# A change to a kernel

A Trainium2 kernel in raw Bass for eight cores. Each change is traced through the code before it is run; then its result is given, and at the end why.

## The inputs

From the reference program:

~~~python
kernel_name = 'mk_prb_d1_jaxref_1024_d7de15'
~~~

The reference program's inputs, by name, type and shape, before any split over the cores:

~~~text
L0_attn_x: float32 [4, 4096, 1024]
L0_attn_Wq: float32 [1024, 1024]
L0_attn_bq: float32 [1024]
L0_attn_Wk: float32 [1024, 1024]
L0_attn_bk: float32 [1024]
L0_attn_Wv: float32 [1024, 1024]
L0_attn_bv: float32 [1024]
L0_attn_Wo: float32 [1024, 1024]
L0_attn_bo: float32 [1024]
L0_attn_W1: float32 [1024, 4096]
L0_attn_b1: float32 [4096]
L0_attn_W2: float32 [4096, 1024]
L0_attn_b2: float32 [1024]
L0_attn_g1: float32 [1024]
L0_attn_beta1: float32 [1024]
L0_attn_g2: float32 [1024]
L0_attn_beta2: float32 [1024]
L0_ffn_W1: float32 [8, 1024, 4096]
L0_ffn_b1: float32 [8, 4096]
L0_ffn_W2: float32 [8, 4096, 1024]
L0_ffn_b2: float32 [8, 1024]
~~~

## The kernel

This version passes the check below. Parts that the changes do not touch are left out, as marked.

~~~python
import numpy as np
import concourse.bass as bass
import concourse.mybir as mybir
from concourse.bass_utils import run_bass_kernel_spmd
F32 = mybir.dt.float32
BF16 = mybir.dt.bfloat16
I32 = mybir.dt.int32
U32 = mybir.dt.uint32
AF = mybir.ActivationFunctionType
OP = mybir.AluOpType
AXX = mybir.AxisListType.X
D = 1024
KC = 8
NPAIR = 8
# ... lines 15 to 17 left out
NGOWN = 16
# ... lines 19 to 25 left out
KB = 1024
BIG, SMALL, NBIG, NSMALL = 512, 256, 4, 3
PAR_ROWS = NBIG * BIG + NSMALL * SMALL
SLOT_ROWS = 2 * PAR_ROWS
NSLOT = 2 * (NBIG + NSMALL)
def large(par, i):
    return par * PAR_ROWS + i * BIG, 4
def small(par, i):
    return par * PAR_ROWS + NBIG * BIG + i * SMALL, 2
SLOTS = [large(0, 0), large(0, 1), large(0, 2), small(0, 0),
# ... lines 36 to 42 left out
W_ROWS = NEXP * 16 * 128
# ... lines 44 to 63 left out
class Mem:
# ... lines 65 to 74 left out
    def dram(self):
# ... lines 76 to 89 left out
        self.bq_pp = dt("bq_pp", [128, KC])
        self.bv_pp = dt("bv_pp", [128, KC])
# ... lines 92 to 97 left out
        self.e2_c = dt("e2_c", [16, NPAIR * 128])
# ... lines 99 to 104 left out
    def sb(self, name, shape, dtype, off, end):
        per = int(np.prod(shape[1:])) * mybir.dt.size(dtype)
        assert off % 32 == 0 and off + per <= end, (name, off, per, end)
        assert self.base + off + per <= SBUF_TOP, (name, off, per)
        return self.nc.alloc_sbuf_tensor_at(name, list(shape), dtype, offset=self.base + off)
    def sbuf(self):
        sb = self.sb
        self.ring = sb("ring", [128, NU * 2048], BF16, 0, 128 * KB)
        self.wk_sb = sb("wk_sb", [128, KC * D], BF16, 0, 16 * KB)
        self.wv_sb = sb("wv_sb", [128, KC * D], BF16, 16 * KB, 32 * KB)
        self.xt = [sb(f"xt{i}", [128, D], F32, (32 + 4 * i) * KB, 56 * KB) for i in range(6)]
        self.kmax = [sb(f"kmax{i}", [128, D], F32, (56 + 4 * i) * KB, 64 * KB) for i in range(2)]
        at = (96, 100, 104, 108, 88, 92)
        self.xr = [sb(f"xr{i}", [128, D], F32, at[i] * KB, (at[i] + 4) * KB) for i in range(NXR)]
        self.row1 = sb("row1", [128, 3 * D], F32, 112 * KB, 124 * KB)
        self.lnb = [sb(f"lnb{i}", [128, D], BF16, (124 + 2 * i) * KB, 128 * KB) for i in range(2)]
        self.xntm = sb("xntm", [128, NGOWN * D], BF16, 64 * KB, 96 * KB)
        self.xo = [sb(f"xo{i}", [128, D], BF16, (96 + 2 * i) * KB, 104 * KB) for i in range(4)]
        self.xoT = [sb(f"xoT{i}", [128, D], BF16, (104 + 2 * i) * KB, 108 * KB) for i in range(2)]
        self.ktm = [sb(f"ktm{i}", [128, D], BF16, (108 + 2 * i) * KB, 112 * KB) for i in range(2)]
        self.vtm = [sb(f"vtm{i}", [128, D], BF16, (112 + 2 * i) * KB, 116 * KB) for i in range(2)]
        self.ksum = sb("ksum", [128, D], F32, 116 * KB, 120 * KB)
        self.hf = sb("hf", [128, FFC * 1024], BF16, 64 * KB, 128 * KB)
        self.q_sb = [sb(f"q_sb{i}", [128, KC * 512], BF16, (128 + 8 * i) * KB, 160 * KB)
                     for i in range(4)]
        self.he = sb("he", [128, FFC * BIG], BF16, 128 * KB, 160 * KB)
        self.rt = [sb(f"rt{i}", [128, D], F32, (128 + 4 * i) * KB, 160 * KB) for i in range(8)]
        self.wq_sb = sb("wq_sb", [128, KC * D], BF16, 160 * KB, 176 * KB)
        self.g_sb = sb("g_sb", [128, NPAIR * D], BF16, 160 * KB, 176 * KB)
# ... lines 134 to 140 stand in the diff
        self.ye = [sb(f"ye{i}", [128, 4 * 512], F32, (184 + 8 * i) * KB, 200 * KB)
                   for i in range(2)]
        self.b2s = sb("b2s", [128, D], F32, 200 * KB, 204 * KB)
        self.c_bf = [sb("c_bf0", [128, 4 * D], BF16, 160 * KB, 168 * KB),
                     sb("c_bf1", [128, 4 * D], BF16, 176 * KB, 184 * KB)]
        self.b2_row = sb("b2_row", [128, D], F32, 168 * KB, 172 * KB)
        self.g2_row = sb("g2_row", [128, D], F32, 172 * KB, 176 * KB)
        self.be2_row = sb("be2_row", [128, D], F32, 200 * KB, 204 * KB)
        at = (184, 188, 192, 196, 160, 164, 176, 180)
        self.xa = [sb(f"xa{i}", [128, D], F32, at[i] * KB, (at[i] + 4) * KB) for i in range(8)]
        r = 120 * KB
        e = 128 * KB
        self.cmp = sb("cmp", [128, 752], F32, r, e)
        self.t9 = sb("t9", [128, 144], F32, r + 3008, e)
        self.oh = sb("oh", [128, 128], BF16, r + 3584, e)
        self.rk = sb("rk", [128, 256], F32, r + 3840, e)
        self.pa = sb("pa", [128, 128], F32, r + 4864, e)
        self.pb = sb("pb", [128, 128], F32, r + 5376, e)
        self.hu = sb("hu", [128, 64], F32, r + 5888, e)
# ... lines 160 to 162 left out
        s = 192 * KB
        e = 204 * KB
        self.e2_sb = sb("e2_sb", [16, NPAIR * 128], BF16, s, e)
        self.m_sb = sb("m_sb", [128, NPAIR * 128], BF16, s + 2048, e)
# ... lines 167 to 170 left out
        self.ksbd = sb("ksbd", [128, NPAIR * 16], BF16, s + 11264, e)
        self.ones_f = sb("ones_f", [128, 128], F32, s + 11520, e)
        s = 204 * KB
# ... lines 174 to 177 left out
        self.bq_sb = sb("bq_sb", [128, KC], F32, s + 928, e)
        self.bv_sb = sb("bv_sb", [128, KC], F32, s + 960, e)
# ... lines 180 to 185 left out
        self.nmr = sb("nmr", [128, NGOWN], F32, s + 1888, e)
        self.xn01 = sb("xn01", [128, 2 * NGOWN], F32, s + 1952, e)
        self.pos = sb("pos", [128, 2 * NGOWN], I32, s + 2080, e)
# ... lines 189 to 194 left out
        self.lnv = sb("lnv", [128, 16], F32, s + 3712, e)
        self.lnr0 = sb("lnr0", [128, 16], F32, s + 3776, e)
        self.lnt = sb("lnt", [128, 16], F32, s + 3840, e)
        self.lnr = sb("lnr", [128, 16], F32, s + 3904, e)
    def sems(self):
        al = self.nc.alloc_semaphore
        self.dve_own = al("dve_own")
# ... lines 202 to 204 left out
        self.wk_in = al("wk_in")
# ... lines 206 to 214 left out
        self.xn_rdy = al("xn_rdy")
# ... lines 216 to 233 left out
        self.g_mm = al("g_mm")
# ... lines 235 to 249 left out
        self.l1_v = al("l1_v")
        self.l1_r0 = al("l1_r0")
# ... lines 252 to 256 left out
        self.c_st = [al("c_st0"), al("c_st1")]
# ... lines 258 to 284 left out
NQ = 4 * KC
NBLK = 16
# ... lines 287 to 293 left out
def ffn_unit_free(m, j):
    hb, u = divmod(j, 32)
    if u < 16:
        return m.fh_mm, hb * 64 + 4 * u + 4
    half, v = divmod(u - 16, 8)
    return m.fy_mm, hb * FFN_Y + half * 16 + 8 + v + 1
def moe_unit_in(m, s, u):
    return m.w_in[u], 16 * (s + 1)
def ffn_unit_in(m, j):
    return m.w_in[j % FFN_RING], 16 * (NSLOT + j // FFN_RING + 1)
def q_chunks(g):
    tt, i = g // 4 - 1, g % 4
    if tt < 0 or tt > 3 or i == 3:
        return []
    return [tt * KC + n for n in range(3 * i, min(3 * i + 3, KC))]
def xr_in(m, blk):
    s = blk % NXR
    return m.x_in[s], 16 * ((NG - s + NXR - 1) // NXR + blk // NXR + 1)
def xa_at(blk):
# ... lines 313 to 318 stand in the diff
    return buf.rearrange("p (k t) -> p k t", t=width)[:, :, first:first + 128]
def gpsimd_unit(m, g, bound, s, u):
    if s:
        g.wait_ge(*moe_unit_free(m, s - 1, u))
    c = s * 16 + u % 16
    g.indirect_dma_start(
        out=ring_at(m, u), out_offset=None, in_=m.ew1u if u < 16 else m.ew2u,
        in_offset=bass.IndirectOffsetOnAxis(ap=m.idx[:, c:c + 1].bitcast(U32), axis=0),
        bounds_check=bound, oob_is_err=False).then_inc(m.w_in[u], 16)
def gpsimd_ffn_unit(m, g, j):
    if j < FFN_RING:
        g.wait_ge(*moe_unit_free(m, NSLOT - 1, j))
    else:
        g.wait_ge(*ffn_unit_free(m, j - FFN_RING))
    u = j % 32
    src = m.f1u if u < 16 else m.f2u
    g.dma_start(out=ring_at(m, j % FFN_RING),
                in_=src[(u % 16) * 128:(u % 16 + 1) * 128, :]).then_inc(m.w_in[j % FFN_RING], 16)
def gpsimd_b1(m, g, s):
    if s >= 2:
        g.wait_ge(m.eh_rl, (s - 1) * FFC)
    g.indirect_dma_start(
        out=m.b1s[s % 2][:], out_offset=None, in_=m.eb1_pp,
        in_offset=bass.IndirectOffsetOnAxis(ap=m.idb[:, s:s + 1].bitcast(U32), axis=0)
    ).then_inc(m.b1_in[s % 2], 16)
def gpsimd_b2(m, g, s):
    if s:
# ... lines 346 to 351 stand in the diff
    ).then_inc(m.b2_in, 16)
def gpsimd_ksum(m, g, i):
    g.wait_ge(m.k_rdy, i + 1)
    if i == 0:
        g.tensor_copy(m.ksum[:], m.ktm[0][:]).then_inc(m.ks_acc, 1)
    else:
        g.wait_ge(m.ks_acc, i)
        g.tensor_add(m.ksum[:], m.ksum[:], m.ktm[i % 2][:]).then_inc(m.ks_acc, 1)
WQ_AT = 0
WO_AT = 20
SCATTER_AT = 22
def gpsimd_scatter(m, g, c):
    i = c % NGOWN
    g.indirect_dma_start(
        out=m.xslot,
        out_offset=bass.IndirectOffsetOnAxis(ap=m.pos[:, c:c + 1].bitcast(U32), axis=0),
        in_=m.xntm[:, i * D:(i + 1) * D], in_offset=None).then_inc(m.scat, 16)
def gpsimd_gather(m, g, blk, par):
    s, n = xa_at(blk)
    c = par * NGOWN + blk
# ... lines 372 to 382 left out
    g.tensor_add(m.xa[s][:], m.xa[s][:], m.be2_row[:]).then_inc(m.xa_b, 1)
def gpsimd_rb(m, g, blk):
    g.wait_ge(m.r_in[blk % 8], 16 * (blk // 8 + 1))
    if blk == 0:
        g.wait_ge(m.row2_in, 16 * 3)
    r = m.rt[blk % 8]
    g.tensor_add(r[:], r[:], m.b2_row[:]).then_inc(m.r_b, 1)
def gpsimd_program(m, g):
    bound = g.to_reg(W_ROWS - 1)
    g.dma_start(out=m.ident[:], in_=m.ident_c).then_inc(m.id_in, 16)
    for src, dst, sem in ((m.wk, m.wk_sb, m.wk_in), (m.wv, m.wv_sb, m.wv_in)):
        for k in range(KC):
            g.dma_start(out=dst[:, k * D:(k + 1) * D],
                        in_=src[k * 128:(k + 1) * 128, :]).then_inc(sem, 16)
        if src is m.wk:
            g.dma_start(out=m.bk_sb[:], in_=m.bk_row).then_inc(m.wk_in, 16)
            g.dma_start(out=m.onesrow[:], in_=m.ones_c[0:1, :]).then_inc(m.wk_in, 16)
    g.dma_start(out=m.e2_sb[:], in_=m.e2_c).then_inc(m.rk_in, 16)
    g.dma_start(out=m.tri[:], in_=m.tri_c).then_inc(m.rk_in, 16)
# ... lines 402 to 409 stand in the diff
            k = i - WO_AT
            g.wait_ge(m.q_mm, NQ)
            g.wait_ge(m.v_mm, NGOWN)
            g.dma_start(out=m.wo_sb[:, k * D:(k + 1) * D],
                        in_=m.wo[k * 128:(k + 1) * 128, :]).then_inc(m.wo_in, 16)
        if i == SCATTER_AT:
            g.wait_ge(m.pos_rdy, 1)
            g.wait_ge(m.zfill, 16 * 11)
        if SCATTER_AT <= i < SCATTER_AT + 8:
            for j in range(4):
                gpsimd_scatter(m, g, 4 * (i - SCATTER_AT) + j)
    g.wait_ge(m.v_mm, NG)
    for u in range(8):
        gpsimd_unit(m, g, bound, 0, u)
    g.wait_ge(m.row1_in, 16)
    g.wait_ge(m.m_rdy, 1)
    for blk in range(NBLK):
# ... lines 427 to 436 stand in the diff
    for k in range(NXR):
        g.wait_ge(m.l1_st[k], 16 * ((NBLK - k + NXR - 1) // NXR))
    for u in range(22, 31):
# ... lines 440 to 450 stand in the diff
    for hb in range(2):
        for u in range(32):
            j = hb * 32 + u + FFN_RING
            if j < N_FFN_U:
                gpsimd_ffn_unit(m, g, j)
            if u < 8:
                gpsimd_rb(m, g, hb * 8 + u)
            if 8 <= u < 12:
                gpsimd_gather(m, g, hb * 8 + u - 8, 0)
                if u > 8:
                    gpsimd_gather(m, g, hb * 8 + u - 9, 1)
                if u > 9:
                    gpsimd_xb(m, g, hb * 8 + u - 10)
        gpsimd_gather(m, g, hb * 8 + 3, 1)
        gpsimd_xb(m, g, hb * 8 + 2)
        gpsimd_xb(m, g, hb * 8 + 3)
        for b in range(4, 8):
            gpsimd_gather(m, g, hb * 8 + b, 0)
# ... lines 469 to 472 left out
        gpsimd_xb(m, g, hb * 8 + 7)
def sync_x(m, y, g):
    s = g % 6
    if g >= 6:
        y.wait_ge(m.xn_rdy, g - 5)
    y.dma_start(out=m.xt[s][:], in_=m.xs[g * 128:(g + 1) * 128, :]).then_inc(m.x_in[s], 16)
def sync_slot_x(m, y, s):
    row, nb = SLOTS[s]
    if s >= 1:
        y.wait_ge(m.xsl_tr, blocks_before(s))
    y.dma_start(out=m.xsl[:, 0:nb * D].rearrange("p (b d) -> p b d", d=D),
                in_=m.xslot[row:row + nb * 128, :].rearrange("(b p) d -> p b d", p=128)
                ).then_inc(m.xsl_in, 16)
def sync_program(m, y):
    sync_x(m, y, 0)
    sync_x(m, y, 1)
    y.dma_start(out=m.cv[:], in_=m.cv_c).then_inc(m.sp_c, 16)
    y.dma_start(out=m.bq_sb[:], in_=m.bq_pp).then_inc(m.sp_c, 16)
# ... lines 491 to 498 stand in the diff
            y.wait_ge(m.zt_rdy, 1)
            y.dma_start(out=m.xslot[i * 512:(i + 1) * 512, :]
                        .rearrange("(b p) d -> p b d", p=128),
                        in_=m.zt[:].unsqueeze(1).to_broadcast([128, 4, D])
                        ).then_inc(m.zfill, 16)
    y.wait_ge(m.kv_mm, NG)
    y.wait_ge(m.ks_acc, NG)
    y.wait_ge(m.xn_tr, NG)
    y.wait_ge(m.scat, 16 * 2 * NGOWN)
    for blk in range(4):
        sync_xr(m, y, blk)
    y.wait_ge(m.m_rdy, 1)
    y.dma_start(out=m.row1[:], in_=m.rows1).then_inc(m.row1_in, 16)
    sync_xr(m, y, 4)
# ... lines 513 to 529 stand in the diff
            y.wait_ge(m.eh_mm, (NSLOT - 1) * FFC)
            y.wait_ge(m.xsl_tr, blocks_before(NSLOT))
            sync_c(m, y, 0)
        row, nb = SLOTS[s]
        for half in range(2):
            y.wait_ge(m.ey_cp, 2 * s + half + 1)
            y.dma_start(out=m.yslot[row:row + nb * 128, half * 512:(half + 1) * 512]
                        .rearrange("(b p) d -> p b d", p=128),
                        in_=m.ye[half][:, 0:nb * 512].rearrange("p (b d) -> p b d", d=512)
                        ).then_inc(m.ye_st[half], 16)
    y.dma_start(out=m.b2_row[:], in_=m.rows2[:, 0:D]).then_inc(m.row2_in, 16)
    y.dma_start(out=m.g2_row[:], in_=m.rows2[:, D:2 * D]).then_inc(m.row2_in, 16)
    y.dma_start(out=m.be2_row[:], in_=m.rows2[:, 2 * D:3 * D]).then_inc(m.row2_in, 16)
    for blk in range(8):
        y.dma_start(out=m.rt[blk][:],
                    in_=m.x1d[blk * 128:(blk + 1) * 128, :]).then_inc(m.r_in[blk], 16)
    for half in range(2):
        y.wait_ge(m.ye_st[half], 16 * NSLOT)
    for blk in range(4):
# ... lines 549 to 551 left out
    for blk in range(4, 12):
# ... lines 553 to 560 left out
    for blk in range(12, NBLK):
        sync_xa(m, y, blk)
    for blk in range(8, NBLK):
# ... lines 564 to 577 left out
def sync_cT_store(m, y, i):
    y.wait_ge(m.l1_T, i + 1)
    tt, b = divmod(i, 4)
    y.dma_start(out=m.cT[tt * 128:(tt + 1) * 128, b * D:(b + 1) * D],
                in_=m.cst[i % 2][:]).then_inc(m.c_st[i % 2], 16)
# ... lines 583 to 594 left out
def xn_lhs(m, k, g):
    if g < NGOWN:
# ... lines 597 to 599 left out
def tensor_xn_T(m, t, bk, g):
    src = m.xntm[:, g * D:(g + 1) * D] if g < NGOWN else m.xo[g % 4][:]
    t.wait_ge(m.xn_rdy, g + 1)
    bk.claim(t, 4)
    for k in range(KC):
        ins = t.transpose(m.psb[4][:, k * 128:(k + 1) * 128], src[:, k * 128:(k + 1) * 128],
                          m.ident[:])
    ins.then_inc(m.xn_tr, 1)
    bk.emptied(4, m.xT_rdy, g + 1)
def tensor_q(m, t, bk, i):
    tt, n = divmod(i, KC)
    if i == 0:
        t.wait_ge(m.wq_in, 16 * KC)
    bk.claim(t, 7)
    for k in range(KC):
        ins = t.matmul(m.ps[7][:], m.wq_sb[:, k * D + n * 128:k * D + (n + 1) * 128],
                       m.xnT[tt % 2][:, k * 512:(k + 1) * 512],
                       start=(k == 0), stop=(k == KC - 1))
    ins.then_inc(m.q_mm, 1)
    bk.emptied(7, m.q_exp, i + 1)
def tensor_kv(m, t, g):
    t.wait_ge(m.k_rdy, g + 1)
    t.wait_ge(m.v_cp, g + 1)
    for p in range(NPAIR):
        sl = slice(p * 128, (p + 1) * 128)
        ins = t.matmul(m.ps[5 + p // 4][:, (p % 4) * 128:(p % 4 + 1) * 128],
# ... lines 626 to 632 stand in the diff
    t.wait_ge(m.zt_rdy, 1)
    for b in (5, 6):
        t.matmul(ps[b][:], m.zt[:, 0:128], m.zt[:, 0:512], start=True, stop=False)
    tensor_xn_T(m, t, bk, 0)
    for g in range(NG):
        if g + 1 < NG:
            tensor_xn_T(m, t, bk, g + 1)
        t.wait_ge(m.xT_rdy, g + 1)
        if g == 0:
            t.wait_ge(m.wk_in, 16 * (KC + 2))
        for hh in range(2):
            bk.claim(t, hh)
        for k in range(KC):
            for hh in range(2):
                t.matmul(ps[hh][:], xn_lhs(m, k, g),
                         m.wk_sb[:, k * D + hh * 512:k * D + (hh + 1) * 512],
                         start=(k == 0), stop=False)
        for hh in range(2):
            ins = t.matmul(ps[hh][:], m.onesrow[:], m.bk_sb[0:1, hh * 512:(hh + 1) * 512],
# ... lines 652 to 657 left out
        if g == 0:
            t.wait_ge(m.wv_in, 16 * KC)
        for hh in range(2):
            bk.claim(t, 2 + hh)
        for k in range(KC):
            for hh in range(2):
                ins = t.matmul(ps[2 + hh][:], xn_lhs(m, k, g),
                               m.wv_sb[:, k * D + hh * 512:k * D + (hh + 1) * 512],
                               start=(k == 0), stop=(k == KC - 1))
# ... lines 667 to 675 left out
        if g == RANK_AT:
# ... lines 677 to 685 left out
def tensor_ksum(m, t, bk):
# ... lines 687 to 695 left out
    for p in range(NPAIR):
# ... lines 697 to 702 left out
def tensor_g(m, t, bk):
    t.wait_ge(m.wo_in, 16 * KC)
    for i in range(2 * NPAIR):
# ... lines 706 to 708 left out
        t.matmul(m.ps[b][:], m.m_sb[:, p * 128:(p + 1) * 128],
                 m.wo_sb[:, p * D + hh * 512:p * D + (hh + 1) * 512],
                 start=True, stop=True).then_inc(m.g_mm, 1)
        bk.emptied(b, m.g_cpa if hh else m.g_cp, p + 1)
def tensor_den(m, t, bk, tt):
# ... lines 714 to 718 left out
    for p in range(NPAIR):
        ins = t.matmul(m.ps[b][0:16, :], m.ksbd[:, p * 16:(p + 1) * 16],
                       m.q_sb[tt][:, p * 512:(p + 1) * 512], start=(p == 0), stop=(p == NPAIR - 1))
    ins.then_inc(m.den_mm, 1)
    bk.emptied(b, m.den_inv, tt + 1)
def tensor_zb(m, t, bk, i):
    tt, p = divmod(i, NPAIR)
# ... lines 726 to 731 left out
def tensor_attn(m, t, bk, i):
    tt, blk = divmod(i, 4)
    q = m.q_sb[tt]
    t.wait_ge(m.qz, (tt + 1) * NPAIR)
    if i == 0:
        t.wait_ge(m.g_cp, NPAIR)
        t.wait_ge(m.g_cpa, NPAIR)
    pb = 4 + 2 * (i % 2)
    for hh in range(2):
        bk.claim(t, pb + hh)
        for p in range(NPAIR):
            ins = t.matmul(m.ps[pb + hh][:], q[:, p * 512 + blk * 128:p * 512 + (blk + 1) * 128],
                           m.g_sb[:, p * D + hh * 512:p * D + (hh + 1) * 512],
                           start=(p == 0), stop=(p == NPAIR - 1))
        bk.emptied(pb + hh, m.l1_add, i + 1)
    ins.then_inc(m.at_mm, 1)
def tensor_l1_T(m, t, bk, i):
    b = 2 + i % 2
    t.wait_ge(m.l1_bf, i + 1)
    bk.claim(t, b)
    for k in range(KC):
        ins = t.transpose(m.psb[b][:, k * 128:(k + 1) * 128],
                          m.lnb[i % 2][:, k * 128:(k + 1) * 128], m.ident[:])
    ins.then_inc(m.l1_tr, 1)
    bk.emptied(b, m.l1_T, i + 1)
def tensor_attention(m, t, bk):
    for tt in range(4):
        tensor_den(m, t, bk, tt)
    tensor_g(m, t, bk)
    for i in range(NPAIR):
        tensor_zb(m, t, bk, i)
    for i in range(NBLK):
        tensor_attn(m, t, bk, i)
# ... lines 765 to 772 stand in the diff
    bk.claim(t, b)
    for k in range(KC):
        ins = t.transpose(m.psb[b][:, k * 128:(k + 1) * 128],
                          m.xsl[:, blk * D + k * 128:blk * D + (k + 1) * 128], m.ident[:])
    ins.then_inc(m.xsl_tr, 1)
    bk.emptied(b, m.xsl_T, blocks_before(s) + blk + 1)
def tensor_expert(m, t, bk, s):
# ... lines 780 to 786 stand in the diff
    t.wait_ge(m.xsl_T, blocks_before(s + 1))
    for n in range(FFC):
        u = n // 2
        if n % 2 == 0:
            t.wait_ge(*moe_unit_in(m, s, u))
        b = hset[n % 4]
        bk.claim(t, b)
        wt = ring_at(m, u)
        for k in range(KC):
            o = (n % 2) * 1024 + k * 128
            ins = t.matmul(ps[b][:, 0:w], wt[:, o:o + 128], xT[:, k * BIG:k * BIG + w],
# ... lines 798 to 805 stand in the diff
            u = 16 + half * 8 + v
            t.wait_ge(*moe_unit_in(m, s, u))
            wt = ring_at(m, u)
            for cc in range(4):
                c = 4 * v + cc
                if half == 0 and v == 0:
                    t.wait_ge(m.eh_rl, s * FFC + c + 1)
                elif half == 0 and cc == 0:
                    t.wait_ge(m.eh_rl, s * FFC + c + 4)
                for blk in range(nb):
                    if c == 0:
                        bk.claim(t, yset[blk])
                    ins = t.matmul(ps[yset[blk]][:],
                                   m.he[:, c * BIG + blk * 128:c * BIG + (blk + 1) * 128],
                                   wt[:, cc * 512:(cc + 1) * 512],
                                   start=(c == 0), stop=(c == FFC - 1))
            ins.then_inc(m.ey_mm, 1)
            if half == 0 and s + 1 < NSLOT and v >= 3 and v - 3 < SLOTS[s + 1][1]:
                tensor_slot_T(m, t, bk, s + 1, v - 3, hset[v - 3])
        for blk in range(nb):
            bk.emptied(yset[blk], m.ey_cp, 2 * s + half + 1)
def tensor_ffn(m, t, bk):
    ps = m.ps
    for hb in range(2):
        t.wait_ge(m.c_in, 16 * 2 * (hb + 1))
        for n in range(FFC):
# ... lines 832 to 835 left out
            for sub in range(2):
                b = 4 + (2 * n + sub) % 4
                bk.claim(t, b)
                for k in range(KC):
                    o = (n % 2) * 1024 + k * 128
                    c = m.c_bf[sub].rearrange("p (b k t) -> p b k t", k=KC, t=128)[:, :, k, :]
                    ins = t.matmul(ps[b][:], wt[:, o:o + 128], c,
                                   start=(k == 0), stop=(k == KC - 1))
# ... lines 844 to 850 left out
                    if quad == 0:
                        t.wait_ge(*ffn_unit_in(m, j))
                    wt = ring_at(m, j % FFN_RING)
                    for cc in range(4):
                        c = 4 * v + cc
                        if half == 0 and quad == 0:
                            t.wait_ge(m.fh_rl, hb * 64 + 2 * c + 2)
                        for blk in range(4):
                            if c == 0:
                                bk.claim(t, ys[blk])
                            o = c * 1024 + quad * 512 + blk * 128
                            ins = t.matmul(ps[ys[blk]][:], m.hf[:, o:o + 128],
                                           wt[:, cc * 512:(cc + 1) * 512],
                                           start=(c == 0), stop=(c == FFC - 1))
                    ins.then_inc(m.fy_mm, 1)
                for blk in range(4):
                    bk.emptied(ys[blk], m.fy_add, hb * 16 + half * 8 + quad * 4 + blk + 1)
def tensor_program(m, t):
    bk = Banks()
# ... lines 870 to 877 stand in the diff
def vector_stats(m, v, own, b):
    for j in range(2):
        g = 2 * b + j
        s = g % 6
        v.wait_ge(m.x_in[s], 16 * (g // 6 + 1))
        for hh in range(2):
            ins = v.bn_stats(m.bst[:, (2 * j + hh) * 6:(2 * j + hh + 1) * 6],
                             m.xt[s][:, hh * 512:(hh + 1) * 512])
    own.mark(ins)
    own.settle(v)
    for j in range(2):
        g = 2 * b + j
        ins = v.bn_aggr(m.mv[:, 2 * g:2 * g + 2], m.bst[:, 12 * j:12 * j + 12])
    own.mark(ins)
    own.settle(v)
    var = m.mv[:, 4 * b:4 * b + 4].rearrange("p (g two) -> p g two", two=2)[:, :, 1]
    v.tensor_scalar(m.ve[:, 2 * b:2 * b + 2], var, EPS_LN, None, op0=OP.add).then_inc(m.st_v, 1)
def vector_norm(m, v, own, b):
    sl = slice(2 * b, 2 * b + 2)
# ... lines 897 to 905 left out
    for g in (2 * b, 2 * b + 1):
# ... lines 907 to 909 left out
        if g < NGOWN:
            dst = m.xntm[:, g * D:(g + 1) * D]
            v.tensor_scalar(m.xn01[:, 2 * g:2 * g + 2], xt[:, 0:2], mean, rs,
                            op0=OP.subtract, op1=OP.mult)
            v.tensor_scalar(m.nmr[:, g:g + 1], mean, -1.0, rs, op0=OP.mult, op1=OP.mult)
        else:
            dst = m.xo[g % 4][:]
            if g >= NGOWN + 4:
                v.wait_ge(m.xn_tr, g - 3)
        v.tensor_scalar(dst, xt[:], mean, rs, op0=OP.subtract, op1=OP.mult).then_inc(m.xn_rdy, 1)
def bc(ap, shape, axis):
    return ap.unsqueeze(axis).to_broadcast(shape)
def vector_route(m, v, own, piece):
    cv = m.cv
    ge = OP.is_ge
    u = m.hu[:, 0:16]
    t1 = m.hu[:, 16:32]
    t2 = m.hu[:, 32:48]
    gr = m.gr
    v3 = lambda x: x.rearrange("p (a b) -> p a b", b=4)
    if piece == 0:
        v.wait_ge(m.sp_c, 16 * N_SP_C)
        x2 = m.xn01[:].rearrange("p (g two) -> p g two", two=2)
        own.mark(v.tensor_add(u, x2[:, :, 0], x2[:, :, 1]))
        own.settle(v)
        c47 = m.cmp[:].rearrange("p (a b) -> p a b", b=47)
        k47 = bc(cv[:, CV_K47:CV_K47 + 47], [128, 16, 47], 1)
        own.mark(v.tensor_tensor(c47, bc(u, [128, 16, 47], 2), k47, op=ge))
        own.settle(v)
        own.mark(v.tensor_reduce(out=t1, in_=c47, op=OP.add, axis=AXX))
        own.settle(v)
        own.mark(v.tensor_scalar(u, u, -1.0, None, op0=OP.mult))
        own.settle(v)
        own.mark(v.tensor_tensor(c47, bc(u, [128, 16, 47], 2), k47, op=ge))
        own.settle(v)
        own.mark(v.tensor_reduce(out=t2, in_=c47, op=OP.add, axis=AXX))
        own.settle(v)
    elif piece == 1:
        own.mark(v.scalar_tensor_tensor(u, t1, 48.0, t2, op0=OP.add, op1=OP.subtract))
        own.settle(v)
        c11 = m.cmp[:, 0:176].rearrange("p (a b) -> p a b", b=11)
        own.mark(v.tensor_tensor(c11, bc(u, [128, 16, 11], 2),
                                 bc(cv[:, CV_K8:CV_K8 + 11], [128, 16, 11], 1), op=ge))
        own.settle(v)
        own.mark(v.tensor_reduce(out=t1, in_=c11, op=OP.add, axis=AXX))
# ... lines 955 to 992 left out
        own.mark(v.tensor_reduce(out=q, in_=c8, op=OP.add, axis=AXX))
# ... lines 994 to 997 left out
        own.mark(v.tensor_reduce(out=b0, in_=c4, op=OP.add, axis=AXX))
# ... lines 999 to 1002 left out
        own.mark(v.tensor_reduce(out=o4, in_=v3(o), op=OP.add, axis=AXX))
        own.settle(v)
        own.mark(v.tensor_scalar(o4, o4, 4.0, None, op0=OP.is_equal))
# ... lines 1006 to 1011 left out
        own.mark(v.tensor_scalar(b0, b0, 4.0, None, op0=OP.min))
# ... lines 1013 to 1023 left out
        own.mark(v.tensor_scalar(si, sn, 0.0, None, op0=OP.max))
# ... lines 1025 to 1030 left out
    elif piece == 4:
        bp, bn, sp = gr[:, 32:40], gr[:, 40:48], gr[:, 64:72]
        lim, first, small = gr[:, 80:88], gr[:, 88:96], gr[:, 96:104]
        v.tensor_scalar(lim, bn, float(BIG), None, op0=OP.mult)
        v.tensor_scalar(first, bp, float(BIG), None, op0=OP.mult)
        own.mark(v.tensor_scalar(small, sp, float(SMALL), float(NBIG * BIG),
# ... lines 1037 to 1047 left out
        own.mark(v.tensor_tensor(p3, rk3, bc(lim, sh, 2), op=ge))
        own.settle(v)
        own.mark(v.tensor_tensor(p3, p3, bc(small, sh, 2), op=OP.mult))
        own.settle(v)
        own.mark(v.tensor_tensor(p3, p3, rk3, op=OP.add))
        own.settle(v)
        own.mark(v.tensor_tensor(p3, p3, bc(first, sh, 2), op=OP.add))
# ... lines 1055 to 1059 left out
        own.mark(v.tensor_reduce(out=pf, in_=pr, op=OP.add, axis=AXX))
# ... lines 1061 to 1063 left out
    else:
# ... lines 1065 to 1082 left out
        own.mark(v.tensor_reduce(out=es, in_=cs, op=OP.add, axis=AXX))
# ... lines 1084 to 1098 left out
        own.mark(v.tensor_scalar(e, e, 2.0, None, op0=OP.mult))
        own.settle(v)
        own.mark(v.tensor_scalar(e4[:, 1], e4[:, 1], 1.0, None, op0=OP.add))
        own.settle(v)
        own.mark(v.tensor_scalar(e3[:, 1], e3[:, 1], 1.0, None, op0=OP.add))
        own.settle(v)
        v.tensor_copy(m.ide[:], e)
        ei = gr[:, 118:132]
        own.mark(v.tensor_scalar(ei, e, 128.0, cv[:, CV_P:CV_P + 1], op0=OP.mult, op1=OP.add))
        own.settle(v)
        v.tensor_copy(m.idb[:], ei)
        ew, eq = gr[:, 132:146], gr[:, 146:159]
        own.mark(v.tensor_tensor(eq, e[:, 1:14], e[:, 0:13], op=OP.is_equal))
        own.settle(v)
        own.mark(v.tensor_scalar(eq, eq, NO_COPY, None, op0=OP.mult))
        own.settle(v)
        own.mark(v.tensor_scalar(ew, e, 2048.0, None, op0=OP.mult))
        own.settle(v)
        own.mark(v.tensor_add(ew[:, 1:14], ew[:, 1:14], eq))
        own.settle(v)
        ix = m.cmp[:, 64:288].rearrange("p (s u) -> p s u", u=16)
        own.mark(v.tensor_tensor(ix, bc(ew, [128, NSLOT, 16], 2),
# ... lines 1121 to 1127 stand in the diff
    own.mark(v.memset(m.ksbd[:], 0.0))
    vector_stats(m, v, own, 0)
    vector_norm(m, v, own, 0)
    vector_stats(m, v, own, 1)
    vector_norm(m, v, own, 1)
    for g in range(NG):
        b = g // 2 + 2
        if b < NG // 2:
            if g % 2 == 0:
                vector_stats(m, v, own, b)
            else:
                vector_norm(m, v, own, b)
        km = m.kmax[g % 2]
        k = m.ktm[g % 2]
        if g == RANK_AT + 1:
            vector_route(m, v, own, 2)
        v.wait_ge(m.k_mm, g + 1)
        for hh in range(2):
            v.tensor_scalar(km[:, hh * 512:(hh + 1) * 512], m.ps[hh][:], 0.0, None,
# ... lines 1147 to 1150 left out
        if g in ROUTE:
            vector_route(m, v, own, ROUTE[g])
# ... lines 1153 to 1160 left out
def vector_kv(m, v):
# ... lines 1162 to 1165 left out
    for p in range(NPAIR):
# ... lines 1167 to 1176 left out
def vector_q(m, v, i):
    n = i % KC
# ... lines 1179 to 1184 left out
def vector_q_elu(m, v, i):
    tt, n = divmod(i, KC)
# ... lines 1187 to 1191 left out
def vector_qz(m, v, i):
    tt, p = divmod(i, NPAIR)
# ... lines 1194 to 1198 left out
def vector_ln_stats(m, v, own, x, i, sem):
# ... lines 1200 to 1205 left out
    v.tensor_scalar(m.lnv[:, i:i + 1], m.lnm[:, 2 * i + 1:2 * i + 2], EPS_LN, None,
                    op0=OP.add).then_inc(sem, 1)
def vector_ln_rstd(m, v, own, i):
    r0, t, ve, r = (x[:, i:i + 1] for x in (m.lnr0, m.lnt, m.lnv, m.lnr))
# ... lines 1210 to 1217 left out
def vector_l1_first(m, v, own, i):
# ... lines 1219 to 1227 left out
    vector_ln_stats(m, v, own, x1, i, m.l1_v)
def vector_l1_second(m, v, own, i):
    x1 = m.xr[i % NXR]
    v.wait_ge(m.l1_r0, i + 1)
    vector_ln_rstd(m, v, own, i)
    own.mark(v.scalar_tensor_tensor(x1[:], x1[:], m.lnm[:, 2 * i:2 * i + 1], m.row1[:, D:2 * D],
                                    op0=OP.subtract, op1=OP.mult))
    own.settle(v)
    v.scalar_tensor_tensor(x1[:], x1[:], m.lnr[:, i:i + 1], m.row1[:, 2 * D:3 * D],
                           op0=OP.mult, op1=OP.add).then_inc(m.l1_out, 1)
def vector_attention(m, v, own):
    vector_kv(m, v)
    for p in range(NPAIR):
        v.wait_ge(m.g_mm, 2 * p + 1)
        v.tensor_copy(m.g_sb[:, p * D:p * D + 512], m.ps[4 + 2 * p % 4][:]).then_inc(m.g_cp, 1)
    for i in range(NPAIR):
        vector_qz(m, v, i)
    v.wait_ge(m.row1_in, 16)
    for i in range(NBLK):
        vector_l1_first(m, v, own, i)
# ... lines 1248 to 1262 stand in the diff
    hi = s % 2
    hset = [4 * hi + i for i in range(4)]
    oset = [4 * (1 - hi) + i for i in range(4)]
    b2 = m.b2s
# ... lines 1267 to 1273 stand in the diff
        v.wait_ge(m.ey_mm, s * MOE_Y + half * 8 + 8)
        if s:
            v.wait_ge(m.ye_st[half], 16 * s)
        elif half == 0:
            for k in range(2):
                v.wait_ge(m.c_st[k], 16 * NBLK // 2)
        for blk in range(nb):
            ins = v.scalar_tensor_tensor(m.ye[half][:, blk * 512:(blk + 1) * 512],
                                         m.ps[yset[blk]][:], 0.5,
                                         b2[:, half * 512:(half + 1) * 512],
                                         op0=OP.mult, op1=OP.add)
        ins.then_inc(m.ey_cp, 1)
def vector_l2_first(m, v, own, blk):
    v.wait_ge(m.fy_add, (blk // 8) * 16 + 8 + blk % 8 + 1)
    vector_ln_stats(m, v, own, m.rt[blk % 8], blk, m.l2_v)
def vector_l2_second(m, v, own, blk):
    r = m.rt[blk % 8]
    v.wait_ge(m.l2_r0, blk + 1)
    vector_ln_rstd(m, v, own, blk)
# ... lines 1293 to 1296 left out
    v.scalar_tensor_tensor(r[:], r[:], m.lnr[:, blk:blk + 1], m.xa[xa_at(blk)[0]][:],
                           op0=OP.mult, op1=OP.add).then_inc(m.o_rdy, 1)
def vector_ffn(m, v, own):
    for hb in range(2):
        for half in range(2):
            for quad in range(2):
                v.wait_ge(m.fy_mm, hb * FFN_Y + half * 16 + quad * 8 + 8)
                for b in range(4):
                    blk = hb * 8 + quad * 4 + b
                    r = m.rt[blk % 8][:, half * 512:(half + 1) * 512]
                    v.wait_ge(m.r_b, blk + 1)
                    v.tensor_add(r, r, m.ps[4 * quad + b][:]).then_inc(m.fy_add, 1)
                if half:
                    for b in range(4):
                        blk = hb * 8 + quad * 4 + b
                        vector_l2_first(m, v, own, blk)
                    for b in range(4):
                        vector_l2_second(m, v, own, hb * 8 + quad * 4 + b)
def vector_program(m, v):
# ... lines 1316 to 1322 stand in the diff
def scalar_rsqrt(a, own, r0, ve, sem):
    own.mark(a.activation(r0, ve, AF.Ln))
    own.settle(a)
    a.activation(r0, r0, AF.Exp, scale=-0.5).then_inc(sem, 1)
def scalar_stat(m, a, own, b):
    a.wait_ge(m.st_v, b + 1)
    scalar_rsqrt(a, own, m.r0[:, 2 * b:2 * b + 2], m.ve[:, 2 * b:2 * b + 2], m.st_r0)
def scalar_xT(m, a, g):
    src = m.psb[4][:].rearrange("p (k t) -> p k t", t=128)
    a.wait_ge(m.xn_tr, g + 1)
    if g < NGOWN:
        tt = g // 4
        dst = by_feature(m.xnT[tt % 2], 512, g % 4 * 128)
        if tt >= 2:
            a.wait_ge(m.q_mm, (tt - 1) * KC)
    else:
        dst = by_feature(m.xoT[g % 2], 128, 0)
        if g >= NGOWN + 2:
            a.wait_ge(m.v_mm, g - 1)
# ... lines 1342 to 1368 left out
def scalar_q(m, a, i):
    tt, n = divmod(i, KC)
# ... lines 1371 to 1376 left out
    own.mark(a.activation(ps, ps, AF.Ln, bias=m.cv[0:16, CV_E:CV_E + 1]))
# ... lines 1378 to 1385 left out
def scalar_l1_T(m, a, i):
    b = 2 + i % 2
    a.wait_ge(m.l1_tr, i + 1)
    if i >= 2:
        a.wait_ge(m.c_st[i % 2], 16 * (i // 2))
    a.copy(m.cst[i % 2][:], m.psb[b][:]).then_inc(m.l1_T, 1)
def scalar_l1_bf(m, a, i):
    a.wait_ge(m.l1_out, i + 1)
    if i >= 2:
        a.wait_ge(m.l1_tr, i - 1)
    a.copy(m.lnb[i % 2][:], m.xr[i % NXR][:]).then_inc(m.l1_bf, 1)
def scalar_attention(m, a, own):
    a.wait_ge(m.ks_mm, 1)
    a.wait_ge(m.k_rdy, NG)
    a.copy(m.kmax[0][:, 0:512], m.ps[2][:])
    a.copy(m.kmax[0][:, 512:1024], m.ps[3][:]).then_inc(m.ks_cp, 1)
    for tt in range(4):
        scalar_den(m, a, own, tt)
    for p in range(NPAIR):
        a.wait_ge(m.g_mm, 2 * p + 2)
# ... lines 1406 to 1422 stand in the diff
    a.wait_ge(m.b1_in[s % 2], 16 * (s // 2 + 1))
    if s == 0:
        a.wait_ge(m.at_mm, NBLK)
# ... lines 1426 to 1436 stand in the diff
        if hb == 0:
            a.wait_ge(m.ey_cp, 2 * NSLOT)
            a.wait_ge(m.ey_mm, NSLOT * MOE_Y)
        else:
            a.wait_ge(m.fy_mm, FFN_Y)
        for n in range(FFC):
            for sub in range(2):
                i = 2 * n + sub
                a.wait_ge(m.fh_mm, hb * 64 + i + 1)
                a.activation(m.hf[:, n * 1024 + sub * 512:n * 1024 + (sub + 1) * 512],
                             m.ps[4 + i % 4][:], AF.Relu,
                             bias=m.b1_sb[:, n:n + 1]).then_inc(m.fh_rl, 1)
        for b in range(8):
            blk = hb * 8 + b
            a.wait_ge(m.l2_v, blk + 1)
            scalar_rsqrt(a, own, m.lnr0[:, blk:blk + 1], m.lnv[:, blk:blk + 1], m.l2_r0)
def scalar_program(m, a):
    own = Own(m.act_own)
# ... lines 1455 to 1461 stand in the diff
    with m.nc.Block() as block:
        @block.tensor
        def _(t):
            tensor_program(m, t)
        @block.vector
        def _(v):
            vector_program(m, v)
        @block.scalar
        def _(a):
            scalar_program(m, a)
        @block.gpsimd
        def _(g):
            gpsimd_program(m, g)
        @block.sync
        def _(y):
            sync_program(m, y)
    return m.nc
def pp(vec):
    return np.ascontiguousarray(vec.reshape(-1, 128).T)
# ... lines 1481 to 1496 left out
def pair_rows():
    e2 = np.zeros((16, NPAIR * 128), np.float32)
    for p in range(NPAIR):
# ... lines 1500 to 1532 left out
        own = x[seq, half * TOWN:(half + 1) * TOWN]
# ... lines 1534 to 1547 left out
~~~

## The check

Each version is built for the chip and then run in the instruction-level simulator with its race detector on. The run must end, and the outputs must be finite and agree with the reference within bounds. A version can fail by a data race, a semaphore race, a deadlock, NaN or inf, wrong values, a read of memory that it has not written, or a refusal by the build. The simulator fills memory that was never written with NaN and refuses most reads of bytes that still belong to an earlier tile.

## Change 1, to the kernel above

~~~diff
--- before.py
+++ after.py
@@ -134,7 +134,9 @@
         self.xnT = [sb(f"xnT{i}", [128, KC * 512], BF16, (176 + 8 * i) * KB, 192 * KB)
                     for i in range(2)]
         self.wo_sb = sb("wo_sb", [128, KC * D], BF16, 176 * KB, 192 * KB)
-        self.cst = [sb(f"cst{i}", [128, D], BF16, (184 + 2 * i) * KB, 188 * KB) for i in range(2)]
+        self.cst = [sb("cst0", [128, D], BF16, 194 * KB, 196 * KB),
+                    sb("cst1", [128, D], BF16, 200 * KB, 202 * KB)]
+        self.xT0 = sb("xT0", [128, KC * BIG], BF16, 184 * KB, 192 * KB)
         self.xT = [sb(f"xT{i}", [128, KC * BIG], BF16, (160 + 8 * i) * KB, 176 * KB)
                    for i in range(2)]
         self.xsl = sb("xsl", [128, 4 * D], BF16, 176 * KB, 184 * KB)
@@ -313,6 +315,8 @@
     return (blk % 4, blk // 4 + 1) if blk < 12 else (4 + blk % 4, 1)
 def blocks_before(s):
     return sum(x[1] for x in SLOTS[:s])
+def slot_xT(m, s):
+    return m.xT[s % 2] if s else m.xT0
 def ring_at(m, pos):
     return m.ring[:, pos * 2048:(pos + 1) * 2048]
 def by_feature(buf, width, first):
@@ -346,6 +350,7 @@
         g.wait_ge(m.ey_cp, 2 * s)
     else:
         g.wait_ge(m.qz, NQ)
+        g.wait_ge(m.c_st[1], 16 * NBLK // 2)
     g.indirect_dma_start(
         out=m.b2s[:], out_offset=None, in_=m.eb2,
         in_offset=bass.IndirectOffsetOnAxis(ap=m.ide[:, s:s + 1].bitcast(U32), axis=0)
@@ -402,8 +407,8 @@
     g.dma_start(out=m.ones_bf[:], in_=m.ones_c).then_inc(m.rk_in, 16)
     for i in range(NG):
         gpsimd_ksum(m, g, i)
-        if WQ_AT <= i < WQ_AT + 4:
-            for k in range(2 * (i - WQ_AT), 2 * (i - WQ_AT) + 2):
+        if WQ_AT <= i < WQ_AT + 2:
+            for k in range(4 * (i - WQ_AT), 4 * (i - WQ_AT) + 4):
                 g.dma_start(out=m.wq_sb[:, k * D:(k + 1) * D],
                             in_=m.wq[k * 128:(k + 1) * 128, :]).then_inc(m.wq_in, 16)
         if WO_AT <= i < WO_AT + KC:
@@ -427,10 +432,12 @@
         g.wait_ge(m.xr_n, blk + 1)
         x = m.xr[blk % NXR]
         g.tensor_add(x[:], x[:], m.row1[:, 0:D]).then_inc(m.xr_b, 1)
-        if blk == 2:
+        if 4 <= blk < 12:
+            gpsimd_unit(m, g, bound, 0, blk + 4)
+        if blk == 12:
             g.wait_ge(m.scat, 16 * 2 * NGOWN)
-        if 2 <= blk < 9:
-            for u in range(8 + 2 * (blk - 2), 10 + 2 * (blk - 2)):
+        if 12 <= blk < 15:
+            for u in range(16 + 2 * (blk - 12), 18 + 2 * (blk - 12)):
                 gpsimd_unit(m, g, bound, 0, u)
     gpsimd_b1(m, g, 0)
     g.wait_ge(m.l1_bf, NBLK)
@@ -440,11 +447,12 @@
         gpsimd_unit(m, g, bound, 0, u)
     g.wait_ge(m.l1_tr, NBLK)
     gpsimd_unit(m, g, bound, 0, 31)
-    gpsimd_b2(m, g, 0)
     for s in range(1, NSLOT):
         gpsimd_b1(m, g, s)
         for u in range(NU):
             gpsimd_unit(m, g, bound, s, u)
+            if s == 1 and u == 10:
+                gpsimd_b2(m, g, 0)
         gpsimd_b2(m, g, s)
     for j in range(FFN_RING):
         gpsimd_ffn_unit(m, g, j)
@@ -491,8 +499,9 @@
     y.dma_start(out=m.bv_sb[:], in_=m.bv_pp).then_inc(m.sp_c, 16)
     y.dma_start(out=m.b1_sb[:], in_=m.b1_pp).then_inc(m.sp_c, 16)
     y.dma_start(out=m.ones_f[:], in_=m.ones_c).then_inc(m.sp_c, 16)
-    y.wait_ge(m.wk_in, 16 * (KC + 2))
     for g in range(2, NG):
+        if g == 4:
+            y.wait_ge(m.wk_in, 16 * (KC + 2))
         sync_x(m, y, g)
         if 12 <= g < 23:
             i = g - 12
@@ -513,17 +522,19 @@
     sync_xr(m, y, 5)
     for blk in range(NBLK):
         sync_x1_store(m, y, blk)
-        if blk >= 2:
-            sync_cT_store(m, y, blk - 2)
         if blk >= 1 and blk - 1 + NXR < NBLK:
             sync_xr(m, y, blk - 1 + NXR)
-    sync_slot_x(m, y, 0)
+        if blk == 3:
+            y.wait_ge(m.g_mm, 2 * NPAIR)
+            sync_slot_x(m, y, 0)
+        if blk >= 3:
+            sync_cT_store(m, y, blk - 3)
     for s in range(NSLOT):
         if s + 1 < NSLOT:
             sync_slot_x(m, y, s + 1)
         if s == 0:
-            sync_cT_store(m, y, NBLK - 2)
-            sync_cT_store(m, y, NBLK - 1)
+            for i in range(NBLK - 3, NBLK):
+                sync_cT_store(m, y, i)
         if s == NSLOT - 1:
             for k in range(2):
                 y.wait_ge(m.c_st[k], 16 * NBLK // 2)
@@ -626,7 +637,8 @@
                        m.vtm[g % 2][:, sl], m.ktm[g % 2][:, sl],
                        start=False, stop=(g == NG - 1 and p % 4 == 3))
     ins.then_inc(m.kv_mm, 1)
-RANK_AT = 16
+RANK_AT = 15
+LATE_T = {5: 12, 10: 13, 14: 14, 18: 15}
 def tensor_phase_a(m, t, bk):
     ps = m.ps
     t.wait_ge(m.id_in, 16)
@@ -765,8 +777,11 @@
         if i < 12:
             tensor_zb(m, t, bk, NPAIR + 2 * i)
             tensor_zb(m, t, bk, NPAIR + 2 * i + 1)
-        if i >= 2:
-            tensor_l1_T(m, t, bk, i - 2)
+        if 3 <= i < 15:
+            tensor_l1_T(m, t, bk, i - 3)
+        if i in (12, 13):
+            for blk in (2 * (i - 12), 2 * (i - 12) + 1):
+                tensor_slot_T(m, t, bk, 0, blk, blk % 2)
 def tensor_slot_T(m, t, bk, s, blk, b):
     if blk == 0:
         t.wait_ge(m.xsl_in, 16 * (s + 1))
@@ -780,7 +795,7 @@
     ps = m.ps
     nb = SLOTS[s][1]
     w = nb * 128
-    xT = m.xT[s % 2]
+    xT = slot_xT(m, s)
     hi = s % 2
     hset = [4 * hi + i for i in range(4)]
     oset = [4 * (1 - hi) + i for i in range(4)]
@@ -798,8 +813,8 @@
                            start=(k == 0), stop=(k == KC - 1))
         ins.then_inc(m.eh_mm, 1)
         bk.emptied(b, m.eh_rl, s * FFC + n + 1)
-        if s == 0 and n in (7, 15):
-            tensor_l1_T(m, t, bk, NBLK - 2 + n // 8)
+        if s == 0 and n in LATE_T:
+            tensor_l1_T(m, t, bk, LATE_T[n])
     for half in range(2):
         yset = oset if half == 0 else hset
         for v in range(8):
@@ -870,8 +885,6 @@
     tensor_phase_a(m, t, bk)
     tensor_ksum(m, t, bk)
     tensor_attention(m, t, bk)
-    for blk in range(SLOTS[0][1]):
-        tensor_slot_T(m, t, bk, 0, blk, 4 + blk)
     for s in range(NSLOT):
         tensor_expert(m, t, bk, s)
     tensor_ffn(m, t, bk)
@@ -1121,7 +1134,7 @@
                                  bc(cv[:, CV_UB:CV_UB + 16], [128, NSLOT, 16], 1), op=OP.add))
         own.settle(v)
         v.tensor_copy(m.idx[:], m.cmp[:, 64:288]).then_inc(m.pos_rdy, 1)
-ROUTE = {13: 0, 14: 1, 18: 3, 19: 4, 20: 5}
+ROUTE = {11: 0, 15: 1, 19: 3, 20: 4, 21: 5}
 def vector_phase_a(m, v, own):
     v.memset(m.zt[:], 0.0).then_inc(m.zt_rdy, 1)
     v.memset(m.m_sb[:], 0.0)
@@ -1248,15 +1261,17 @@
         if i < 12:
             vector_qz(m, v, NPAIR + 2 * i)
             vector_qz(m, v, NPAIR + 2 * i + 1)
+        if i in (12, 13):
+            vector_slot_T(m, v, 0, (2 * (i - 12), 2 * (i - 12) + 1))
         if i:
             vector_l1_second(m, v, own, i - 1)
     vector_l1_second(m, v, own, NBLK - 1)
-def vector_slot_T(m, v, s):
+def vector_slot_T(m, v, s, blocks):
     hi = (s - 1) % 2
-    for blk in range(SLOTS[s][1]):
-        b = 4 * hi + blk
+    for blk in blocks:
+        b = blk % 2 if s == 0 else 4 * hi + blk
         v.wait_ge(m.xsl_tr, blocks_before(s) + blk + 1)
-        v.tensor_copy(by_feature(m.xT[s % 2], BIG, blk * 128),
+        v.tensor_copy(by_feature(slot_xT(m, s), BIG, blk * 128),
                       m.psb[b][:].rearrange("p (k t) -> p k t", t=128)).then_inc(m.xsl_T, 1)
 def vector_expert(m, v, own, s):
     nb = SLOTS[s][1]
@@ -1267,7 +1282,7 @@
     v.wait_ge(m.b2_in, 16 * (s + 1))
     own.mark(v.tensor_scalar(b2[:], b2[:], 0.5, None, op0=OP.mult))
     if s + 1 < NSLOT:
-        vector_slot_T(m, v, s + 1)
+        vector_slot_T(m, v, s + 1, range(SLOTS[s + 1][1]))
     own.settle(v)
     for half in range(2):
         yset = oset if half == 0 else hset
@@ -1316,7 +1331,6 @@
     own = Own(m.dve_own)
     vector_phase_a(m, v, own)
     vector_attention(m, v, own)
-    vector_slot_T(m, v, 0)
     for s in range(NSLOT):
         vector_expert(m, v, own, s)
     vector_ffn(m, v, own)
@@ -1406,17 +1420,27 @@
         a.copy(m.g_sb[:, p * D + 512:(p + 1) * D], m.ps[5 + 2 * p % 4][:]).then_inc(m.g_cpa, 1)
         if p in (3, 5, 7):
             scalar_xr(m, a, p // 2 - 1)
-    for i in range(NBLK):
-        a.wait_ge(m.l1_v, i + 1)
-        scalar_rsqrt(a, own, m.lnr0[:, i:i + 1], m.lnv[:, i:i + 1], m.l1_r0)
+    for i in range(13):
+        scalar_l1_root(m, a, own, i)
         if i + 3 < NBLK:
             scalar_xr(m, a, i + 3)
         if i:
             scalar_l1_bf(m, a, i - 1)
-        if i >= 2:
-            scalar_l1_T(m, a, i - 2)
-    scalar_l1_bf(m, a, NBLK - 1)
-def scalar_expert(m, a, s):
+        if i >= 3:
+            scalar_l1_T(m, a, i - 3)
+    scalar_l1_T(m, a, 10)
+    scalar_l1_T(m, a, 11)
+def scalar_l1_root(m, a, own, i):
+    a.wait_ge(m.l1_v, i + 1)
+    scalar_rsqrt(a, own, m.lnr0[:, i:i + 1], m.lnv[:, i:i + 1], m.l1_r0)
+def scalar_l1_late(m, a, own, n):
+    if n in (0, 6, 10):
+        scalar_l1_root(m, a, own, {0: 13, 6: 14, 10: 15}[n])
+    if n in (3, 8, 12, 15):
+        scalar_l1_bf(m, a, {3: 12, 8: 13, 12: 14, 15: 15}[n])
+    if n - 1 in LATE_T:
+        scalar_l1_T(m, a, LATE_T[n - 1])
+def scalar_expert(m, a, own, s):
     nb = SLOTS[s][1]
     w = nb * 128
     hset = [4 * (s % 2) + i for i in range(4)]
@@ -1426,11 +1450,11 @@
     else:
         a.wait_ge(m.ey_mm, s * MOE_Y)
     for n in range(FFC):
+        if s == 0:
+            scalar_l1_late(m, a, own, n)
         a.wait_ge(m.eh_mm, s * FFC + n + 1)
         a.activation(m.he[:, n * BIG:n * BIG + w], m.ps[hset[n % 4]][:, 0:w], AF.Relu,
                      bias=m.b1s[s % 2][:, n:n + 1]).then_inc(m.eh_rl, 1)
-        if s == 0 and n in (7, 15):
-            scalar_l1_T(m, a, NBLK - 2 + n // 8)
 def scalar_ffn(m, a, own):
     a.wait_ge(m.sp_c, 16 * N_SP_C)
     for hb in range(2):
@@ -1455,7 +1479,7 @@
     scalar_phase_a(m, a, own)
     scalar_attention(m, a, own)
     for s in range(NSLOT):
-        scalar_expert(m, a, s)
+        scalar_expert(m, a, own, s)
     scalar_ffn(m, a, own)
 def build():
     m = Mem()
~~~

### Trace

1. Hunks, in order.
- `cst0` goes to 194–196 KB and `cst1` to 200–202 KB. New `xT0` sits at 184–192 KB.
- `slot_xT` selects `xT0` for slot 0.
- `gpsimd_b2(0)` gains a wait on `c_st[1]` >= 128 and moves into s=1 after u=10.
- The wq loads run at i=0,1, four each.
- Units 8–15 go at blk 4–11 and 16–21 at blk 12–14, with the `scat` wait at blk 12.
- Sync: the `wk_in` wait moves to g=4, slot 0 is loaded at blk 3 behind `g_mm`, and cT stores lag by 3.
- Tensor: `RANK_AT` becomes 15, `LATE_T` is added, and slot-0 transposes run at i=12,13 in banks 0,1.
- Vector: `ROUTE` is rescheduled and slot 0 is copied at i=12,13.
- Scalar: roots 13–15, bf 12–15 and T 12–13 move into expert 0.

2. `cst0` bytes: `m_sb` is at 192 KB + 2048, that is 194–196 KB. Is it still read? Its printed late reader is `tensor_g`, before any `tensor_l1_T`. `scalar_l1_T` waits `l1_tr` >= i+1, and matmuls complete in program order (the Trainium skill, TensorE page), so T(0) follows that read. `ye[1]` (192–200 KB) covers `cst0` later. Vector's slot 0, half 0 waits `c_st[k]` >= 128 for both k, which closes it.

3. `cst1` bytes: 200–202 KB is s+8192 to s+10240. Whatever lives there is in left-out lines 167–170. `ksbd` (s+11264) and `ones_f` (s+11520) are clear of it. `b2s` at 200–204 KB is written by `gpsimd_b2(0)`, now behind `c_st[1]` >= 128, which is all eight odd stores.

4. `xT0` bytes: 184–192 KB overlaps `xnT1`, `wo_sb` and `ye[0]`. The vector copy waits `xsl_tr`, on PE after `tensor_g` and the q matmuls. `ye[0]` is written after `ey_mm` >= 8, which follows every slot-0 read of `xT0` on PE. The names agree: `vector_slot_T` writes `slot_xT(m, 0)`, and `tensor_expert` reads the same after `xsl_T` >= 4.

5. `xsl` (176–184 KB) loaded at blk 3: it overlaps `wo_sb` and `xnT0`. The new `g_mm` >= 16 covers the last wo read. Earlier sync waits on `scat` cover the DRAM source. The slot 1 load waits `xsl_tr` >= 4.

6. Ring units: 8–13 lie on `xt`, 14–15 on `kmax`, 16–21 on `xntm` 64–88 KB. All are issued after `m_rdy`, and 16–21 also after `scat`. 8+8+6 gives units 0–21, and 22–31 keep their waits on `l1_bf`, `l1_st` and `l1_tr`. None is missed or doubled.

7. Could attention deadlock? Tensor does l1_T(0..11) at i=3..14. Scalar's loop does roots 0–12, bf 0–11 and T 0–9, then T 10,11. At i=12 tensor does l1_T(9), needing bf(9) from scalar i=10, then slot blocks 0,1. Vector copies them before second(11), and bf(11) follows at scalar i=12. T(11) needs `c_st[1]` >= 80, so cT_store(9) at sync blk 12, after x1_store(12). Taking that store to wait `l1_out` 13, second(12) supplies it at vector i=13 from root 12. No cycle appears.

8. Expert 0, late rows.
- Scalar n=0 does root 13, which needs `l1_v` 14. n=3 does bf(12), needing second(12). Tensor after n=5 transposes row 12 into bank 2, last used by n=2.
- Scalar n=6 does root 14, then T(12), before relu 6. Tensor n=6 reclaims bank 2 through `l1_T` 13.
- n=8 does bf(13), n=10 root 15, and n=11 T(13) in bank 3.
- Row 14 follows tensor n=14 in the same bank 2. Its claim needs `eh_rl` 15, and scalar relu 14 gives it without waiting for T(14).
- n=15 does bf(15), with `l1_out` 16 coming from root 15, then T(14). Row 15 after n=18 uses bank 3, copied at n=19.

9. Sync with late rows: cT_store(12) is at blk 15, after x1_store(15), then 13–15 at s=0. T(14) needs `c_st[0]` >= 112, including store 12. That store needs `l1_T` 13 from n=6 and `l1_out` 16 from root 15 at n=10; T(14) is at n=15. T(15) needs store 13, preceded only by `xsl_tr` >= 4. Both progress.

10. Pool: unit (1,10) waits on slot-0 up-projection progress, and `gpsimd_b2(0)` waits for store 15. Row 15 is transposed after n=18 using bf(15), and units 0–15 are resident. Vector waits `b2_in` before copying slot 1, and PE needs those copies only for expert 1. The order holds.

11. Banks 0,1 for slot 0: claim and `emptied(b, xsl_T, ...)` guard them. Block 2 reuses bank 0 after `xsl_T` 1, supplied at vector i=12. Expert 0 reclaims them the same way. The zb bank choice is left out, but claim covers it.

12. Routing: piece 0 at g=11 needs `xn01` through block 15. `vector_norm` at g=11 has b = 11//2+2 = 7, blocks 14,15, just above, so the values exist in program order. Is the same-engine read-after-write settled? The VectorE page says program order alone does not protect such a read. At g=13 the stats(8) and norm(8) settles lay between. Now `v.wait_ge(m.k_mm, 12)`, the kmax writes and left-out lines 1147–1150 do. `k_mm` 12 does not imply the `xn01` write finished. Whether the hidden lines hold a wait that covers it is not shown, so this stays open.

13. Rank at 15: vector piece 1 at g=15 runs after `k_mm` 16, which tensor issues before its rank block. Piece 2 is at the top of g=16. Pieces 3–5 end at g=21, before the scatter at i=22. The wq target 160–176 KB is free early. Delaying the `wk_in` wait only lets `xt[2]` and `xt[3]` load sooner, first use.

14. Weighing: no printed line gives a cycle, an overlapping live buffer or a miscounted semaphore. The riskiest new access on printed lines is `cst1` against `b2s`, closed by `g.wait_ge(m.c_st[1], 16 * NBLK // 2)`. The residual doubt is the `xn01` read at g=11, which would show as a data race, plus the hidden occupant of 200–202 KB. The forecast is a pass.

Verdict before the run: it passes the check (chance of passing: 70 in 100).

### Result

The version failed with a data race.

~~~text
RaceCondition: Single-core race (core 0)
READ(xn01_147) without proper synchronization with prior op WRITE(xn01_147) which is DVE instruction #199, but this READ is only synchronized with DVE instructions through #198.
Prior Instruction I-13660 : DVE TensorScalarPtr out=[dt.float32@xn01_147_set+28:[[32, 128], [1, 2]]] in=[dt.float32@xt2_48_set:[[1024, 128], [1, 2]], dt.float32@mv_141_set+28:[[64, 128], [1, 1]], dt.float32@rstd_145_set+14:[[32, 128], [1, 1]]] op0=AluOpType.subtract reverse0=False op1=AluOpType.mult reverse1=False apply_transpose=False is_tensor_scalar_addr=False is_scalar_tensor_tensor=False is_tensor_tensor_scan=False negate_second_output=False 
Current Instruction I-13670 : DVE TensorTensor out=[dt.float32@hu_122_set:[[64, 128], [1, 16]]] in=[dt.float32@xn01_147_set:[[32, 128], [2, 16]], dt.float32@xn01_147_set+1:[[32, 128], [2, 16]]] op=AluOpType.add  update:S[dve_own]++1
~~~

## Trying a fix

Step 12 left this open. The message's write, `xn01` at +28 from `xt2`, is block 14's: DVE #199, with the read covered only through #198. Piece 0 at g=11 directly reads what `vector_norm(7)` wrote. It must wait for block 15's `xn_rdy`, count 16.

~~~diff
--- before.py
+++ after.py
@@ -943,4 +943,5 @@
     if piece == 0:
         v.wait_ge(m.sp_c, 16 * N_SP_C)
+        v.wait_ge(m.xn_rdy, NGOWN)
         x2 = m.xn01[:].rearrange("p (g two) -> p g two", two=2)
         own.mark(v.tensor_add(u, x2[:, :, 0], x2[:, :, 1]))
~~~

Each block adds one to `xn_rdy` after its `xn01` write, so count 16 is block 15's and covers both blocks of the pair. All 16 increments precede the wait on Vector and later ones follow it, so neither a deadlock nor a count race is added. The patch moves no buffer. What remains is a second fault hidden behind this one, chiefly the left-out occupant of 200–202 KB or the reordered late rows. Chance of passing: 85 in 100.

The patched version passed the check.

The pass confirms that a wait on `xn_rdy` 16 satisfies the check at the early place; the patched version was not run on a chip. The patch cures the fault and keeps the whole change. It also makes piece 0 wait for block 15's full-width `dst` write. "It must wait for block 15's `xn_rdy`" is too narrow: key 12 instead of 11 in `ROUTE` would put the b=8 settles before the read.

## Why change 1 failed

The deciding rule comes from the message: a read on Vector needs a wait or an explicit drain that covers the earlier Vector write. Before the change, the settles of `vector_stats` for b=8 at g=12 stood between those writes and piece 0 at g=13. The Trainium skill's VectorE page also asks for a semaphore, but measured that one intervening DVE op removes the stale read. Here `nmr` and the full-width `dst` of block 15 intervene, so likely only the checker objects (not run).

The trace in hindsight. Step 12 reached the right pair and then left it open on the left-out lines. Step 14 named it as residual doubt, yet outweighed it with "no printed line gives a cycle, an overlapping live buffer or a miscounted semaphore". It also wrongly ranked `cst1` against `b2s` as the riskiest new access on printed lines; the `xn01` read was riskier. That list omits an unordered same-engine read, which the printed lines did show: unmarked writes, then a read, with no printed settle between.

Counting would have sharpened step 12. `tensor_xn_T(m, t, bk, g + 1)` at g=11 waits for `xn_rdy` 13, so `k_mm` 12 covers blocks through 12 and not 14 or 15. The move removed a protection that nothing printed replaced, and that should have driven the forecast to a data race.

Steps 2, 6 and 7 hold when recounted. Step 10 has one false clause: slot 1 is transposed into `hset[v - 3]`, and half 1 of expert 0 claims those same banks, so PE needs the slot-1 copies before that half and not only for expert 1. Its conclusion stands, because store 15 and `gpsimd_b2(0)` do not depend on half 1. The patched version's pass bears that out.

To carry over. When a consumer on the same Vector queue is moved earlier, find the settle or semaphore wait that stood between its unmarked producer writes and its old place, and recount which blocks the remaining waits cover at the new place.
